# A change to a kernel

A Trainium2 kernel in Tile for eight cores. Each change is traced through the code before it is run; then its result is given, and at the end why.

## The inputs

From the reference program:

~~~python
kernel_name = 'mk_xattn_seq_d1_seqx_r2_3674f1'
~~~

The reference program's inputs, by name, type and shape, before any split over the cores:

~~~text
x: bfloat16 [16, 256, 2048]
ctx_4096: bfloat16 [16, 256, 2048]
mask_Bx1x4096_ff1: bfloat16 [16, 1, 2048]
L0_xattn_W_in: bfloat16 [768, 256]
L0_xattn_b_in: bfloat16 [768]
L0_xattn_W_out: bfloat16 [256, 256]
L0_xattn_b_out: bfloat16 [256]
~~~

## The kernel

This version passes the check below.

~~~python
import numpy as np
import concourse.bass as bass
import concourse.tile as tile
from concourse import libnrt, mybir
BF = mybir.dt.bfloat16
F32 = mybir.dt.float32
ACTF = mybir.ActivationFunctionType
ALU = mybir.AluOpType
PSUM = bass.MemoryType.PSUM
POOL, SP = mybir.EngineType.Pool, mybir.EngineType.SP
STEPS = 8
TOK = 512
C = 256
SCALE = 1.0 / float(np.sqrt(32.0))
EPS = 1e-5
def input_shard_spec():
    act = ("core_a", None, ("core_b", "hbm"))
    return {"x": act, "ctx_4096": act, "mask_Bx1x4096_ff1": act}
def _routes():
    arms = [libnrt.ArmIdentity(k, n=128) for k in range(128)]
    return {a.logical: a.pa for a in arms}
def kernel(tc, ins, outs):
    nc = tc.nc
    x, ctx, msk = ins["x"], ins["ctx_4096"], ins["mask_Bx1x4096_ff1"]
    w_in, b_in = ins["L0_xattn_W_in"], ins["L0_xattn_b_in"]
    w_out, b_out = ins["L0_xattn_W_out"], ins["L0_xattn_b_out"]
    out = outs[0]
    pa_of = _routes()
    eye = np.eye(128, dtype=np.float32)
    sel = np.zeros((8, 32, 4), np.float32)
    for r in range(8):
        for q in range(4):
            for s in range(4):
                sel[r, (r // 4 * 4 + q) * 4 + s, s] = 1.0 / 2048.0
    eye_d = nc.inline_tensor(eye, name="eye_const")
    sel_d = nc.inline_tensor(sel, name="sel_const")
    from contextlib import ExitStack
    with ExitStack() as es:
        def pool(name, bufs, **k):
            return es.enter_context(tc.tile_pool(name=name, bufs=bufs, **k))
        cst = pool("cst", 1)
        big = pool("big", 1)
        wk = pool("wk", 2)
        ps_s = pool("ps_s", 2, space=PSUM)
        ps_p = pool("ps_p", 4, space=PSUM)
        ra = [big.tile([128, 2, 4, TOK], BF, name=f"ra{p}") for p in range(STEPS)]
        rb = [big.tile([128, 2, 4, TOK], BF, name=f"rb{p}") for p in range(STEPS)]
        gat = [cst.tile([32, 128], F32, name=f"gat{p}") for p in range(STEPS)]
        cc = es.enter_context(tc.collective(
            replica_groups=[list(range(8))],
            shared_outs=[t[:] for t in ra] + [t[:] for t in rb] + [t[:] for t in gat],
            sems=2 * STEPS,
        ))
        es.enter_context(tc.manual_schedule(engines={mybir.EngineType.PE, mybir.EngineType.Activation, mybir.EngineType.DVE, POOL, SP}))
        win = cst.tile([128, 6, C], BF, name="win")
        wout = cst.tile([128, 2, C], BF, name="wout")
        idf = cst.tile([128, 128], F32, name="idf")
        bt = cst.tile([6, 128], BF, name="bt")
        mrow = cst.tile([32, 128], BF, name="mrow")
        mqr = cst.tile([32, 2, 64], BF, name="mqr")
        mrhs = cst.tile([128, STEPS, TOK], BF, name="mrhs")
        brow = cst.tile([128, C], BF, name="brow")
        bor = cst.tile([33, C], BF, name="bor")
        nc.gpsimd.memset(mrhs[:], 0.0)
        nc.gpsimd.memset(brow[:], 0.0)
        selt = cst.tile([32, 4], F32, name="selt")
        ctall = big.tile([128, STEPS, 2, TOK], BF, name="ctall")
        xall = big.tile([128, STEPS, 2, TOK], BF, name="xall")
        ct = [ctall[:, p] for p in range(STEPS)]
        xt = [xall[:, p] for p in range(STEPS)]
        def load(eng, dst, src, p):
            eng.dma_start(out=dst[p], in_=src[p].rearrange("(k p) t -> p k t", p=128))
        mq_src = msk.rearrange("b o (jj jp c q) -> c (b o jj) jp q", jj=2, jp=2, c=2, q=64)
        nc.sync.dma_start(out=win[:, 0:4], in_=w_in[0:512].rearrange("(m p) c -> p m c", p=128))
        nc.scalar.dma_start(out=idf[:], in_=eye_d[:, :])
        load(nc.sync, ct, ctx, 0)
        nc.scalar.dma_start(out=win[:, 4:6], in_=w_in[512:768].rearrange("(m p) c -> p m c", p=128))
        nc.sync.dma_start(out=bt[0:6, :], in_=b_in.rearrange("(m p) -> m p", p=128))
        nc.sync.dma_start(out=mrow[:], in_=msk.rearrange("b o (j t) -> (b o j) t", t=128))
        for c2 in range(2):
            nc.sync.dma_start(out=mqr[c2 * 16:(c2 + 1) * 16], in_=mq_src[c2])
        nc.sync.dma_start(out=wout[:], in_=w_out.rearrange("(m p) c -> p m c", p=128))
        pid = nc.sync.partition_id()
        load(nc.sync, ct, ctx, 1)
        for r in (0, 32):
            nc.scalar.dma_start(out=bor[r:r + 1, :], in_=b_out.rearrange("(o c) -> o c", o=1))
            nc.scalar.dma_start(out=mrhs[r:r + 1], in_=msk.rearrange("b o t -> o b t"))
        load(nc.sync, xt, x, 0)
        load(nc.sync, ct, ctx, 2)
        load(nc.sync, xt, x, 1)
        nc.sync.dma_start(out=selt[:], in_=sel_d[bass.ds(pid, 1)].rearrange("o r s -> (o r) s"))
        load(nc.sync, ct, ctx, 3)
        load(nc.sync, xt, x, 2)
        for p in range(4, STEPS):
            load(nc.sync, ct, ctx, p)
            load(nc.sync, xt, x, p - 1)
        load(nc.sync, xt, x, STEPS - 1)
        idb = cst.tile([128, 128], BF, name="idb")
        nc.vector.tensor_copy(idb[:], idf[:])
        mh = cst.tile([128, 2], F32, name="mh")
        nc.gpsimd.memset(mh[:], -0.5)
        wT = cst.tile([128, 2, 768], BF, name="wT")
        woT = cst.tile([128, 2, C], BF, name="woT")
        for g in range(2):
            for kt in range(2):
                n = 4 if g == 0 else 2
                t = ps_p.tile([128, 2, 512], BF, name="tw", tag="p")
                for m in range(n):
                    nc.tensor.transpose(t[:, 0, m * 128:(m + 1) * 128], win[:, g * 4 + m, kt * 128:(kt + 1) * 128], idb[:])
                eng = nc.vector.tensor_copy if kt == 0 else nc.scalar.copy
                eng(wT[:, kt, g * 512:g * 512 + n * 128], t[:, 0, 0:n * 128])
        bcol_ps = ps_p.tile([128, 6], BF, name="bcolp", tag="p")
        nc.tensor.transpose(bcol_ps[:], bt[:], idb[0:6, 0:6])
        bcol = cst.tile([128, 6], F32, name="bcol")
        bvb = cst.tile([128, 2, 33], BF, name="bvb")
        nc.vector.tensor_copy(bcol[:], bcol_ps[:])
        nc.vector.tensor_copy(bvb[:], bcol_ps[:, 4:6].unsqueeze(2).broadcast_to([128, 2, 33]))
        m01 = cst.tile([32, 2, 64], F32, name="m01")
        anyk = cst.tile([32, 2], F32, name="anyk")
        meff = cst.tile([32, 2, 64], BF, name="meff")
        mk = cst.tile([128, STEPS, 4], F32, name="mk")
        mq = cst.tile([128, 2, STEPS, 2], F32, name="mq")
        bfull = cst.tile([33, C], F32, name="bfull")
        bhi = cst.tile([33, C], BF, name="bhi")
        def masks():
            nc.vector.tensor_scalar(out=m01[:], in0=mrow[:].rearrange("r (c k) -> r c k", c=2), scalar1=0.0, scalar2=None, op0=ALU.is_gt)
            nc.vector.tensor_reduce(out=anyk[:], in_=m01[:], axis=mybir.AxisListType.X, op=ALU.max)
            nc.vector.tensor_scalar(out=anyk[:], in0=anyk[:], scalar1=-1.0, scalar2=1.0, op0=ALU.mult, op1=ALU.add)
            nc.vector.tensor_tensor(out=meff[:], in0=m01[:], in1=anyk[:].unsqueeze(2).broadcast_to([32, 2, 64]), op=ALU.max)
            mk_ps = ps_p.tile([128, 64], BF, name="mkp", tag="p")
            nc.tensor.transpose(mk_ps[:, 0:32], meff[:].rearrange("r c k -> r (c k)"), idb[0:32, 0:32])
            nc.tensor.transpose(mk_ps[:, 32:64], mqr[:].rearrange("r c k -> r (c k)"), idb[0:32, 0:32])
            nc.vector.tensor_copy(mk[:].rearrange("p a b -> p (a b)"), mk_ps[:, 0:32])
            nc.vector.tensor_copy(mq[:].rearrange("p a b c -> p (a b c)"), mk_ps[:, 32:64])
        def outweights():
            t = ps_p.tile([128, 2, 512], BF, name="two", tag="p")
            for kt in range(2):
                for m in range(2):
                    nc.tensor.transpose(t[:, kt, m * 128:(m + 1) * 128], wout[:, m, kt * 128:(kt + 1) * 128], idb[:])
            nc.vector.tensor_copy(woT[:], t[:, :, 0:C])
            b2_ps = ps_p.tile([33, C], F32, name="b2p", tag="p")
            for kt in range(2):
                nc.tensor.matmul(b2_ps[:], bvb[:, kt], woT[:, kt], start=(kt == 0), stop=(kt == 1))
            for r in (0, 32):
                nc.vector.tensor_tensor(out=bfull[r:r + 1], in0=b2_ps[r:r + 1], in1=bor[r:r + 1], op=ALU.add)
            nc.vector.tensor_copy(brow[0:1], bfull[0:1])
            nc.vector.tensor_copy(bhi[32:33], bfull[32:33])
            nc.vector.tensor_tensor(out=brow[32:33], in0=bfull[32:33], in1=bhi[32:33], op=ALU.subtract)
        Q, K, V, A, U, ATT, ST, MV, RS = ({} for _ in range(9))
        rc = cst.tile([128, STEPS, 2, 2, 8], F32, name="rc")
        def vones(p):
            V[p] = wk.tile([128, 4, 8, 33], BF, name="v")
            nc.gpsimd.tensor_copy(V[p][:, :, :, 32:33], mk[:, p].unsqueeze(2).unsqueeze(3).broadcast_to([128, 4, 8, 1]))
        def qproj(p):
            Q[p] = wk.tile([128, 2, TOK], BF, name="q", bufs=1)
            ps = ps_s.tile([128, 2, TOK], F32, name="qp", tag="s")
            for m in range(2):
                for kt in range(2):
                    nc.tensor.matmul(ps[:, m], wT[:, kt, m * 128:(m + 1) * 128], ct[p][:, kt], start=(kt == 0), stop=(kt == 1), skip_group_check=True)
                nc.vector.tensor_scalar(out=Q[p][:, m], in0=ps[:, m], scalar1=bcol[:, m:m + 1], scalar2=None, op0=ALU.add)
        def kproj(p):
            K[p] = wk.tile([128, 2, TOK], BF, name="k", bufs=1)
            ps = ps_s.tile([128, 2, TOK], F32, name="kp", tag="s")
            for m in range(2):
                for kt in range(2):
                    nc.tensor.matmul(ps[:, m], wT[:, kt, (m + 2) * 128:(m + 3) * 128], ct[p][:, kt], start=(kt == 0), stop=(kt == 1), skip_group_check=True)
                (nc.scalar.copy if m == 0 else nc.vector.tensor_copy)(K[p][:, m], ps[:, m])
        def vproj(p, jj):
            ps = ps_p.tile([128, 2, C], F32, name="vp", tag="p")
            for jp in range(2):
                j = jj * 2 + jp
                for kt in range(2):
                    nc.tensor.matmul(ps[:, jp], ct[p][:, kt, j * 128:(j + 1) * 128], wT[:, kt, 512:768], start=(kt == 0), stop=(kt == 1), skip_group_check=True)
            for jp in range(2):
                j = jj * 2 + jp
                nc.scalar.activation(V[p][:, j, :, 0:32], ps[:, jp].rearrange("p (h d) -> p h d", h=8), ACTF.Copy, scale=mk[:, p, j:j + 1])
        def scores(p):
            s = [ps_s.tile([128, 2, 4, 2, 64], F32, name="sc", tag="s") for _ in range(2)]
            A[p] = [wk.tile([128, 2, 4, 2, 64], BF, name=f"a{rr}") for rr in range(2)]
            q, k = Q[p], K[p]
            for j in range(4):
                for hf in range(2):
                    for c2 in range(2):
                        for r in range(4):
                            tk = slice((2 * j + c2) * 64, (2 * j + c2 + 1) * 64)
                            nc.tensor.matmul(s[r // 2][c2 * 64:(c2 + 1) * 64, r % 2, j, hf], k[32 * r:32 * r + 32, hf, tk], q[32 * r:32 * r + 32, hf, tk],
                                             start=True, stop=True, skip_group_check=True)
            for rr in range(2):
                nc.scalar.activation(A[p][rr][:], s[rr][:], ACTF.Exp, scale=SCALE)
        def values(p):
            a, v = A[p], V[p]
            U[p] = [[ps_p.tile([128, 8, 33], F32, name="u", tag="p") for c2 in range(2)] for jj in range(2)]
            for jj in range(2):
                for h in range(8):
                    for jp in range(2):
                        for c2 in range(2):
                            j = jj * 2 + jp
                            nc.tensor.matmul(U[p][jj][c2][jp * 64:(jp + 1) * 64, h], a[h % 4 // 2][c2 * 64:(c2 + 1) * 64, h % 2, j, h // 4],
                                             v[c2 * 64:(c2 + 1) * 64, j, h], start=True, stop=True, skip_group_check=True)
        def weigh(p):
            rm = wk.tile([128, 2, 2, 8], F32, name="rm")
            att = ATT[p] = wk.tile([128, 2, 2, 8, 32], BF, name="att", bufs=1)
            for jj in range(2):
                for c2 in range(2):
                    nc.vector.reciprocal(rc[:, p, jj, c2].unsqueeze(2), U[p][jj][c2][:, :, 32:33])
            nc.vector.tensor_tensor(out=rm[:], in0=rc[:, p], in1=mq[:, :, p].rearrange("p c j -> p j c").unsqueeze(3).broadcast_to([128, 2, 2, 8]), op=ALU.mult)
            for jj in range(2):
                for c2 in range(2):
                    nc.vector.tensor_tensor(out=att[:, jj, c2], in0=U[p][jj][c2][:, :, 0:32], in1=rm[:, jj, c2].unsqueeze(2).broadcast_to([128, 8, 32]), op=ALU.mult)
        def turn(p):
            tp = ps_p.tile([128, 2, 512], BF, name="tp", tag="p")
            for jj in range(2):
                for c2 in range(2):
                    for ch in range(2):
                        tv = tp[:, ch, jj * 256:(jj + 1) * 256].rearrange("p (j c q) -> p c j q", j=2, c=2)
                        nc.tensor.transpose(tv[:, c2], ATT[p][:, jj, c2].rearrange("p h d -> p (h d)")[:, ch * 128:(ch + 1) * 128], idb[:])
                nc.scalar.copy(ct[p][:, :, jj * 256:(jj + 1) * 256], tp[:, :, jj * 256:(jj + 1) * 256])
        def outproj(p):
            ST[p] = wk.tile([128, 4], F32, name="st")
            for m in range(2):
                ps = ps_p.tile([128, TOK], F32, name="op", tag="p")
                for kt in range(2):
                    nc.tensor.matmul(ps[:], woT[:, kt, m * 128:(m + 1) * 128], ct[p][:, kt], start=(kt == 0), stop=False)
                nc.tensor.matmul(ps[:], brow[:, m * 128:(m + 1) * 128], mrhs[:, p], start=False, stop=True)
                nc.vector.scalar_tensor_tensor(out=ra[p][:, m, 0], in0=ps[:], scalar=0.0, in1=xt[p][:, m], op0=ALU.add, op1=ALU.add, accum_out=ST[p][:, m:m + 1])
        def squares(p):
            for m in range(2):
                junk = wk.tile([128, TOK], BF, name="junk", bufs=1)
                nc.scalar.activation(junk[:], ra[p][:, m, 0], ACTF.Square, accum_out=ST[p][:, 2 + m:3 + m])
        def sums(p):
            stp = ps_p.tile([4, 128], F32, name="stp", tag="p")
            nc.tensor.transpose(stp[:], ST[p][:], idf[:])
            sts = wk.tile([4, 128], F32, name="sts")
            nc.vector.tensor_copy(sts[:], stp[:])
            inc = cc.remote_dma_broadcast_einops(gat[p][:], sts[:], remote_sem=cc.sems[p], repeat="R p f -> S (R p) f")
            return inc
        def moments(p, inc):
            cc.wait_inc(cc.sems[p], inc, acquire=[gat[p][:]])
            tot = ps_p.tile([128, 4], F32, name="tot", tag="p")
            nc.tensor.matmul(tot[:], gat[p][:], selt[:], start=True, stop=True)
            mv = MV[p] = wk.tile([128, 4], F32, name="mv")
            nc.vector.tensor_copy(mv[:], tot[:])
            m2 = wk.tile([128, 2], F32, name="m2")
            nc.vector.tensor_tensor(out=m2[:], in0=mv[:, 0:2], in1=mv[:, 0:2], op=ALU.mult)
            var = wk.tile([128, 2], F32, name="var")
            nc.vector.scalar_tensor_tensor(out=var[:], in0=mv[:, 2:4], scalar=EPS, in1=m2[:], op0=ALU.add, op1=ALU.subtract)
            rs = RS[p] = wk.tile([128, 2], F32, name="rs")
            nc.gpsimd.tensor_tensor(out=rs[:], in0=var[:], in1=mh[:], op=ALU.pow)
        def norm(p):
            for m in range(2):
                nc.vector.tensor_scalar(out=ra[p][:, m, 0], in0=ra[p][:, m, 0], scalar1=MV[p][:, m:m + 1], scalar2=RS[p][:, m:m + 1], op0=ALU.subtract, op1=ALU.mult)
        ov = out.rearrange("n (h c) (r t) -> n c h r t", h=2, r=4)
        def ship(p):
            for arm in tc.SwitchCoreId([POOL, SP], n=128):
                rank = arm.logical % 8
                if rank:
                    to = pa_of[arm.logical - rank]
                    dst = ra[p][:, :, rank] if rank < 4 else rb[p][:, :, rank - 4]
                    for h in range(2):
                        cc.remote_dma(dst[:, h], ra[p][:, h, 0], remote_sem=cc.sems[STEPS + p], pid=to.pnc, routing_id=to.rid,
                                      dma_engine_mask=libnrt.get_dma_mask_from_physical(arm.pa.phys, to.phys))
                else:
                    n_inc = 2 * sum(bin(libnrt.get_dma_mask_from_physical(pa_of[arm.logical + r].phys, arm.pa.phys)).count("1") for r in range(1, 8))
                    cc.wait_inc(cc.sems[STEPS + p], n_inc, acquire=[ra[p][:], rb[p][:]])
                    nc.sync.dma_start(out=ov[p], in_=ra[p][:])
                    nc.sync.dma_start(out=ov[8 + p], in_=rb[p][:])
        INC = {}
        N = STEPS
        qproj(0)
        kproj(0)
        masks()
        vones(0)
        vproj(0, 0)
        vproj(0, 1)
        scores(0)
        outweights()
        for i in range(N + 2):
            if i + 1 < N:
                vones(i + 1)
            if i >= 2:
                moments(i - 2, INC[i - 2])
            if 1 <= i <= N:
                outproj(i - 1)
                squares(i - 1)
            if i >= 2:
                norm(i - 2)
            if i + 1 < N:
                qproj(i + 1)
                kproj(i + 1)
            if 1 <= i <= N:
                INC[i - 1] = sums(i - 1)
            if i < N:
                values(i)
                weigh(i)
            if i >= 2:
                ship(i - 2)
            if i + 1 < N:
                vproj(i + 1, 0)
                vproj(i + 1, 1)
            if i < N:
                turn(i)
            if i + 1 < N:
                scores(i + 1)
~~~

## The check

Each version is built for the chip and then run in the instruction-level simulator with its race detector on. The run must end, and the outputs must be finite and agree with the reference within bounds. A version can fail by a data race, a semaphore race, a deadlock, NaN or inf, wrong values, a read of memory that it has not written, or a refusal by the build. The simulator fills memory that was never written with NaN and refuses most reads of bytes that still belong to an earlier tile. Tile gives a tile its slot at its first write; tiles of one tag take their slots in the order in which the code first writes them, while other ready work may be reordered; a deadlock over slots is found when the kernel is built. The race detector takes semaphore waits and drains, with what follows from them, as order. Queue order serves between TensorE's matmuls and transposes, except in the row-tile case below; on another engine it does not order a compute instruction's write after an earlier compute instruction's read, whatever the distance. It also counts as data races, when nothing orders them, two engines on one PSUM bank and 32-partition quadrant, reads included; two matmuls from different row tiles of one tiling mode into one bank and quadrant; and two Pool instructions in which different Q7 cores both read or both write the same 16 partitions, the cores being counted from each operand's start partition. A wait on an engine's compute instruction covers its earlier compute instructions. Most reads of SBUF or PSUM bytes last written under another tensor's name are refused, padding included.

## Change 1, to the kernel above

~~~diff
--- before.py
+++ after.py
@@ -41,7 +41,7 @@
         cst = pool("cst", 1)
         big = pool("big", 1)
         wk = pool("wk", 2)
-        ps_s = pool("ps_s", 2, space=PSUM)
+        ps_s = pool("ps_s", 4, space=PSUM)
         ps_p = pool("ps_p", 4, space=PSUM)
         ra = [big.tile([128, 2, 4, TOK], BF, name=f"ra{p}") for p in range(STEPS)]
         rb = [big.tile([128, 2, 4, TOK], BF, name=f"rb{p}") for p in range(STEPS)]
@@ -151,41 +151,43 @@
         def vones(p):
             V[p] = wk.tile([128, 4, 8, 33], BF, name="v")
             nc.gpsimd.tensor_copy(V[p][:, :, :, 32:33], mk[:, p].unsqueeze(2).unsqueeze(3).broadcast_to([128, 4, 8, 1]))
+        def proj(p, m):
+            ps = ps_s.tile([128, TOK], F32, name="qk", tag="s")
+            for kt in range(2):
+                nc.tensor.matmul(ps[:], wT[:, kt, m * 128:(m + 1) * 128], ct[p][:, kt], start=(kt == 0), stop=(kt == 1))
+            return ps
         def qproj(p):
             Q[p] = wk.tile([128, 2, TOK], BF, name="q", bufs=1)
-            ps = ps_s.tile([128, 2, TOK], F32, name="qp", tag="s")
+            ps = [proj(p, m) for m in range(2)]
             for m in range(2):
-                for kt in range(2):
-                    nc.tensor.matmul(ps[:, m], wT[:, kt, m * 128:(m + 1) * 128], ct[p][:, kt], start=(kt == 0), stop=(kt == 1), skip_group_check=True)
-                nc.vector.tensor_scalar(out=Q[p][:, m], in0=ps[:, m], scalar1=bcol[:, m:m + 1], scalar2=None, op0=ALU.add)
+                nc.vector.tensor_scalar(out=Q[p][:, m], in0=ps[m][:], scalar1=bcol[:, m:m + 1], scalar2=None, op0=ALU.add)
         def kproj(p):
             K[p] = wk.tile([128, 2, TOK], BF, name="k", bufs=1)
-            ps = ps_s.tile([128, 2, TOK], F32, name="kp", tag="s")
-            for m in range(2):
-                for kt in range(2):
-                    nc.tensor.matmul(ps[:, m], wT[:, kt, (m + 2) * 128:(m + 3) * 128], ct[p][:, kt], start=(kt == 0), stop=(kt == 1), skip_group_check=True)
-                (nc.scalar.copy if m == 0 else nc.vector.tensor_copy)(K[p][:, m], ps[:, m])
-        def vproj(p, jj):
-            ps = ps_p.tile([128, 2, C], F32, name="vp", tag="p")
-            for jp in range(2):
-                j = jj * 2 + jp
-                for kt in range(2):
-                    nc.tensor.matmul(ps[:, jp], ct[p][:, kt, j * 128:(j + 1) * 128], wT[:, kt, 512:768], start=(kt == 0), stop=(kt == 1), skip_group_check=True)
-            for jp in range(2):
-                j = jj * 2 + jp
-                nc.scalar.activation(V[p][:, j, :, 0:32], ps[:, jp].rearrange("p (h d) -> p h d", h=8), ACTF.Copy, scale=mk[:, p, j:j + 1])
+            ps = [proj(p, m + 2) for m in range(2)]
+            nc.scalar.copy(K[p][:, 0], ps[0][:])
+            nc.vector.tensor_copy(K[p][:, 1], ps[1][:])
+        def vproj(p):
+            for jj in range(2):
+                ps = ps_s.tile([128, 2, C], F32, name="vp", tag="s")
+                for jp in range(2):
+                    j = jj * 2 + jp
+                    for kt in range(2):
+                        nc.tensor.matmul(ps[:, jp], ct[p][:, kt, j * 128:(j + 1) * 128], wT[:, kt, 512:768], start=(kt == 0), stop=(kt == 1), skip_group_check=True)
+                for jp in range(2):
+                    j = jj * 2 + jp
+                    nc.scalar.activation(V[p][:, j, :, 0:32], ps[:, jp].rearrange("p (h d) -> p h d", h=8), ACTF.Copy, scale=mk[:, p, j:j + 1])
         def scores(p):
-            s = [ps_s.tile([128, 2, 4, 2, 64], F32, name="sc", tag="s") for _ in range(2)]
-            A[p] = [wk.tile([128, 2, 4, 2, 64], BF, name=f"a{rr}") for rr in range(2)]
+            s = [ps_s.tile([128, 4, 2, 64], F32, name="sc", tag="s") for _ in range(4)]
+            A[p] = [wk.tile([128, 4, 2, 64], BF, name=f"a{rr}") for rr in range(4)]
             q, k = Q[p], K[p]
             for j in range(4):
                 for hf in range(2):
                     for c2 in range(2):
                         for r in range(4):
                             tk = slice((2 * j + c2) * 64, (2 * j + c2 + 1) * 64)
-                            nc.tensor.matmul(s[r // 2][c2 * 64:(c2 + 1) * 64, r % 2, j, hf], k[32 * r:32 * r + 32, hf, tk], q[32 * r:32 * r + 32, hf, tk],
+                            nc.tensor.matmul(s[r][c2 * 64:(c2 + 1) * 64, j, hf], k[32 * r:32 * r + 32, hf, tk], q[32 * r:32 * r + 32, hf, tk],
                                              start=True, stop=True, skip_group_check=True)
-            for rr in range(2):
+            for rr in range(4):
                 nc.scalar.activation(A[p][rr][:], s[rr][:], ACTF.Exp, scale=SCALE)
         def values(p):
             a, v = A[p], V[p]
@@ -195,26 +197,27 @@
                     for jp in range(2):
                         for c2 in range(2):
                             j = jj * 2 + jp
-                            nc.tensor.matmul(U[p][jj][c2][jp * 64:(jp + 1) * 64, h], a[h % 4 // 2][c2 * 64:(c2 + 1) * 64, h % 2, j, h // 4],
+                            nc.tensor.matmul(U[p][jj][c2][jp * 64:(jp + 1) * 64, h], a[h % 4][c2 * 64:(c2 + 1) * 64, j, h // 4],
                                              v[c2 * 64:(c2 + 1) * 64, j, h], start=True, stop=True, skip_group_check=True)
         def weigh(p):
             rm = wk.tile([128, 2, 2, 8], F32, name="rm")
-            att = ATT[p] = wk.tile([128, 2, 2, 8, 32], BF, name="att", bufs=1)
+            ATT[p] = [[wk.tile([128, 8, 32], BF, name=f"att{jj}{c2}", bufs=1) for c2 in range(2)] for jj in range(2)]
             for jj in range(2):
                 for c2 in range(2):
                     nc.vector.reciprocal(rc[:, p, jj, c2].unsqueeze(2), U[p][jj][c2][:, :, 32:33])
             nc.vector.tensor_tensor(out=rm[:], in0=rc[:, p], in1=mq[:, :, p].rearrange("p c j -> p j c").unsqueeze(3).broadcast_to([128, 2, 2, 8]), op=ALU.mult)
             for jj in range(2):
                 for c2 in range(2):
-                    nc.vector.tensor_tensor(out=att[:, jj, c2], in0=U[p][jj][c2][:, :, 0:32], in1=rm[:, jj, c2].unsqueeze(2).broadcast_to([128, 8, 32]), op=ALU.mult)
+                    nc.vector.tensor_tensor(out=ATT[p][jj][c2][:], in0=U[p][jj][c2][:, :, 0:32], in1=rm[:, jj, c2].unsqueeze(2).broadcast_to([128, 8, 32]), op=ALU.mult)
         def turn(p):
-            tp = ps_p.tile([128, 2, 512], BF, name="tp", tag="p")
+            tp = [ps_p.tile([128, 2, 256], BF, name="tp", tag="p") for _ in range(2)]
             for jj in range(2):
                 for c2 in range(2):
                     for ch in range(2):
-                        tv = tp[:, ch, jj * 256:(jj + 1) * 256].rearrange("p (j c q) -> p c j q", j=2, c=2)
-                        nc.tensor.transpose(tv[:, c2], ATT[p][:, jj, c2].rearrange("p h d -> p (h d)")[:, ch * 128:(ch + 1) * 128], idb[:])
-                nc.scalar.copy(ct[p][:, :, jj * 256:(jj + 1) * 256], tp[:, :, jj * 256:(jj + 1) * 256])
+                        tv = tp[jj][:, ch].rearrange("p (j c q) -> p c j q", j=2, c=2)
+                        nc.tensor.transpose(tv[:, c2], ATT[p][jj][c2][:].rearrange("p h d -> p (h d)")[:, ch * 128:(ch + 1) * 128], idb[:])
+            for jj in range(2):
+                nc.scalar.copy(ct[p][:, :, jj * 256:(jj + 1) * 256], tp[jj][:])
         def outproj(p):
             ST[p] = wk.tile([128, 4], F32, name="st")
             for m in range(2):
@@ -228,7 +231,7 @@
                 junk = wk.tile([128, TOK], BF, name="junk", bufs=1)
                 nc.scalar.activation(junk[:], ra[p][:, m, 0], ACTF.Square, accum_out=ST[p][:, 2 + m:3 + m])
         def sums(p):
-            stp = ps_p.tile([4, 128], F32, name="stp", tag="p")
+            stp = ps_s.tile([4, 128], F32, name="stp", tag="s")
             nc.tensor.transpose(stp[:], ST[p][:], idf[:])
             sts = wk.tile([4, 128], F32, name="sts")
             nc.vector.tensor_copy(sts[:], stp[:])
@@ -236,7 +239,7 @@
             return inc
         def moments(p, inc):
             cc.wait_inc(cc.sems[p], inc, acquire=[gat[p][:]])
-            tot = ps_p.tile([128, 4], F32, name="tot", tag="p")
+            tot = ps_s.tile([128, 4], F32, name="tot", tag="s")
             nc.tensor.matmul(tot[:], gat[p][:], selt[:], start=True, stop=True)
             mv = MV[p] = wk.tile([128, 4], F32, name="mv")
             nc.vector.tensor_copy(mv[:], tot[:])
@@ -270,33 +273,33 @@
         kproj(0)
         masks()
         vones(0)
-        vproj(0, 0)
-        vproj(0, 1)
+        vproj(0)
         scores(0)
         outweights()
         for i in range(N + 2):
             if i + 1 < N:
                 vones(i + 1)
+            if 1 <= i <= N:
+                outproj(i - 1)
             if i >= 2:
                 moments(i - 2, INC[i - 2])
             if 1 <= i <= N:
-                outproj(i - 1)
                 squares(i - 1)
-            if i >= 2:
-                norm(i - 2)
             if i + 1 < N:
                 qproj(i + 1)
                 kproj(i + 1)
+            if i < N:
+                values(i)
             if 1 <= i <= N:
                 INC[i - 1] = sums(i - 1)
+            if i >= 2:
+                norm(i - 2)
             if i < N:
-                values(i)
                 weigh(i)
             if i >= 2:
                 ship(i - 2)
             if i + 1 < N:
-                vproj(i + 1, 0)
-                vproj(i + 1, 1)
+                vproj(i + 1)
             if i < N:
                 turn(i)
             if i + 1 < N:
~~~

### Trace

**Step 1. Hunks in the diff's order.**
- `ps_s` goes from 2 to 4 buffers. Its tiles under tag "s" shrink from two banks to one.
- `proj` is new: one [128, TOK] F32 tile "qk" per weight block. `qproj` and `kproj` each call it twice, then evacuate.
- `vproj` loops over `jj` itself and takes its tiles from tag "s".
- `scores` has four tiles `s[r]` and four SBUF tiles `a0..a3`.
- `values` indexes `a[h % 4]`.
- `weigh` writes four `att{jj}{c2}` tiles. `turn` uses two `tp` tiles and copies both after all the transposes.
- `stp` and `tot` move from tag "p" to tag "s".
- The loop is reordered: outproj, moments, squares, qproj/kproj, values, sums, norm, weigh, ship, vproj, turn, scores.

**Step 2. PSUM space.** The "s" tiles are 512 F32 (2048 bytes) for qk, 2·256·4 = 2048 for vp, 4·2·64·4 = 2048 for sc, and less for stp and tot. Four slots make four banks. The "p" maximum is 2048 bytes (`tw`, 2·512·2, and `op`), so four more. The total is 8 banks of 8, and each matmul output lies in one bank.

**Step 3. Do the new SBUF tiles share too few slots?** Four live `a` tiles under one tag with 2 buffers would block, and so would four `att` tiles with `bufs=1`. The names differ, `name=f"a{rr}"` and `name=f"att{jj}{c2}"`. That a name separates slots is shown by `gat{p}` and `ra{p}`: eight live tiles each, from one expression, in pools with one buffer. Bytes: `a` is 4·2·1024 = 8192 against 2·2·2048 = 8192; `att` is 4·512 against 2048. There is no growth.

**Step 4. Head indexing.** `scores` writes head 4·hf + r into `s[r][.., j, hf]`. `values` reads `a[h % 4][.., j, h // 4]`. For h = 6 that is r = 2, hf = 1, written by `k[64:96, 1]`. For h = 3 it is r = 3, hf = 0. These match.

**Step 5. Row tiles in one bank?** In `scores` the row tile is r (32 rows), and the output goes to `s[r]`, so each row tile has its own bank. In `values` the row tile is c2 (64 rows), and the output goes to `U[p][jj][c2]`, again separate banks. The Trainium skill asks for exactly this separation between row tiles. Reuse of a slot by a differently tiled matmul comes after an ACT or DVE read of the former tile, and the slot release waits for that read.

**Step 6. Accumulation bits.** In `vproj` two groups share a bank: jp=0 runs kt 0 and 1 to its end, then jp=1 starts. The Trainium skill says that a first matmul clears the bank's bits but not its data. The jp=0 group has no further matmul, so its sum stays. Each `proj` group is alone in its bank. The `tp` transposes never accumulate.

**Step 7. `turn` shapes.** `tp[jj][:, ch]` has 256 elements, split (j=2, c=2, q=64). `tv[:, c2]` is [128, 2, 64] with runs of 64 bf16: even length and starting at multiples of 128 bytes, so the pairwise transpose write lands properly. The four (ch, c2) pairs cover all of the 2·256 elements, so `tp[jj][:]` reads only written bytes. The copy target `ct[p][:, :, jj*256:(jj+1)*256]` is [128, 2, 256], which is equal. The `att` tiles are fully written as [128, 8, 32] and flatten to 256, with chunks of 128.

**Step 8. "s" slots in a middle trip, i = 4.** First writes in order: tot(2), qk ×4 for pass 5, stp(3), vp ×2, sc ×4, twelve in all. If they are taken round robin:
- tot takes slot 0 after scores(4)'s Exp of trip 3 has read it.
- qk takes 1, 2, 3, 0. The last one needs the `mv` copy of tot, and on DVE that copy precedes the Q evacuations.
- stp takes 1, after Q half 0 is read. vp takes 2 and 3, after Q half 1 and K half 0.
- sc takes 0 to 3, after K half 1, the `sts` copy and the vp activations.

Every freeing read precedes the new writer in the code and depends on no later PE instruction. Before the loop, qk ×4, vp ×2 and sc ×4 follow the same rule.

**Step 9. "p" slots at i = 4.** op ×2, u ×4, tp ×2. op takes the two slots that tp(3) did not take, freed by weigh(3). u needs tp(3) (copied by ACT in trip 3) and op(3) (read by DVE in outproj(3), ahead in the queue). tp waits for the u tiles, whose last readers are weigh's multiplies. Can values ahead of sums block? sums uses tag "s" now, so stp does not need a "p" slot held by u. That closes.

**Step 10. Queue cycles.** DVE: STT(3), mv/m2/var(2), Q(5), K(5), sts(3), norm(2), weigh(4). norm waits for Pool's `pow`, which waits for the earlier `var`. `sts` waits for stp, which follows values(4) on PE; values needs A(4) and V(4) from trip 3. ACT: squares(3), K copy, vp activations, turn copies, Exp. squares waits for STT(3), not for moments. No edge points forward.

**Step 11. Across cores.** moments(2) waits for sums(2), sent in trip 3; sums(3) still precedes ship(2). Rank 0 waiting in ship(2) has therefore already sent what its peers need for moments(3), and the peers' ship(2) needs only norm(2). Each pass keeps its own semaphores and `INC` value. The last trips: i=8 does outproj(7), moments(6), sums(7), ship(6); i=9 does moments(7), norm(7), ship(7). i=1 does outproj(0) and sums(0) without moments.

**Step 12. Reordered data.** outproj(3) before moments(2) touches `ra[3]` and `ST[3]`; `ST` has two slots, and ST(1) was last read by sums(1). norm(2) writes `ra[2]` after squares(2) of trip 3 and before ship(2). `Q` and `K` with one buffer are rewritten after scores(4) of trip 3. `V[5]` takes the slot of `V[3]`, read in trip 3. `ct[4]` is overwritten by turn(4) after vproj(4) of trip 3.

**Step 13. Engine rules.** Pool gets no PSUM operand. Each new DVE and ACT instruction has at most one PSUM tensor input and writes SBUF. How `wait_inc` is placed is not printed, but its order relative to the Pool and SP work is unchanged.

**Step 14. Weighing.** No fault was found. The riskiest access is the score matmul into a slot just left by vp or stp, closed by the release after the `V` activations and the `sts` copy. The forecast is a pass.

Verdict before the run: it passes the check (chance of passing: 88 in 100).

### Result

The version passed the check.

## Why change 1 passed

A near version deadlocked:

~~~text
concourse.bass_interp.DeadlockException: Deadlock detected!
Tile stp_663 (needed by I-664, InstMatmult from kernel.py::235) is waiting for a slot of tag 'p' of pool 'ps_p' (bufs=4); all of that tag's slots are held by u_595, u_596, u_597, u_598.
If the tiles on a line above must be live at the same time, raise bufs= for their tag or give some of them another tag.
Core 0, ins I-666, InstTensorCopy from kernel.py::237 deadlocked waiting for instruction I-664, InstMatmult from kernel.py::235 to complete in instruction I-666
[cut]
~~~

From that version to this one:

~~~diff
--- before.py
+++ after.py
@@ -232,5 +232,5 @@
                 nc.scalar.activation(junk[:], ra[p][:, m, 0], ACTF.Square, accum_out=ST[p][:, 2 + m:3 + m])
         def sums(p):
-            stp = ps_p.tile([4, 128], F32, name="stp", tag="p")
+            stp = ps_s.tile([4, 128], F32, name="stp", tag="s")
             nc.tensor.transpose(stp[:], ST[p][:], idf[:])
             sts = wk.tile([4, 128], F32, name="sts")
@@ -240,5 +240,5 @@
         def moments(p, inc):
             cc.wait_inc(cc.sems[p], inc, acquire=[gat[p][:]])
-            tot = ps_p.tile([128, 4], F32, name="tot", tag="p")
+            tot = ps_s.tile([128, 4], F32, name="tot", tag="s")
             nc.tensor.matmul(tot[:], gat[p][:], selt[:], start=True, stop=True)
             mv = MV[p] = wk.tile([128, 4], F32, name="mv")
~~~

The place that could most easily have broken is `sums`, which the change moves behind `values(i)`. `values(i)` opens four `u` tiles in tag "p", which has four slots, and only `weigh(i)`, later on DVE, reads them for the last time. What keeps it right is `stp = ps_s.tile([4, 128], F32, name="stp", tag="s")`: the transpose takes an "s" slot, freed by the Q and K evacuations, which stand ahead of it.

The near version has `stp` in tag "p". Its message says that `stp_663` waits for a slot held by `u_595` to `u_598`, and that I-666, the `sts` copy, waits for I-664, the transpose. The code closes the ring: the `sts` copy stands before `weigh` on DVE, and `weigh` must free the slots. In the kernel before the change `stp` also used "p", but `sums` ran before `values`, so no `u` of that trip was open. The rule is in the message and the code: a tile gets its slot at its first write, and DVE keeps the written order under `manual_schedule`, as the message bears out. `tot` also differs, but `moments` stands before `values`, and the message does not name it.

The trace in hindsight. The forecast was right. Step 9 decided it, with "sums uses tag "s" now, so stp does not need a "p" slot held by u", and step 10 lists `sts(3)` before `weigh(4)`, the order that closes the ring in the near version.

The recount agrees: 8 banks, twelve "s" tiles in a middle trip, 8192 bytes for `a` before and after.

Step 14 named the score matmul as the riskiest access; the near run points to `stp`. Step 13 left open how `wait_inc` is placed: as called here it executes nothing and holds no engine, and this core's later accesses of the acquired buffers wait for the count. What waits on rank 0 in step 11 is therefore the pair of output DMAs in `ship`. The pass settles the doubts over slots and row tiles for the checker only; no chip run is shown.

To carry over. When a change moves a PSUM-using step between the writers and the readers of tiles that fill a tag, check that the moved step's own tile does not need a slot of that tag or, if it does, that its evacuation does not stand ahead of the freeing reads on the same engine. Here the `sts` copy still stands ahead of `weigh`, and the other tag alone keeps it right.
